# A change to a kernel

A Trainium2 kernel in raw Bass. Each change is traced through the code before it is run; then its result is given, and at the end why.

## The inputs

From the reference program:

~~~python
kernel_name = 'mk_audio_tower_d1_tok_audfeat256_r4_a49ae5'
~~~

The reference program's inputs, by name, type and shape:

~~~text
x: float32 [32, 4, 250]
L0_tok_W1: float32 [64, 4]
L0_tok_b1: float32 [64]
L0_tok_W2: float32 [64, 64]
L0_tok_b2: float32 [64]
L0_tok_W3: float32 [64, 4]
L0_tok_b3: float32 [64]
L0_tok_W4: float32 [64, 64]
L0_tok_b4: float32 [64]
L0_attn_e: float32 [4, 512, 64]
L0_attn_p: float32 [512, 64]
L0_attn_ln_scale: float32 [64]
L0_attn_W_q: float32 [8, 64, 64]
L0_attn_W_k: float32 [8, 64, 64]
L0_attn_W_v: float32 [8, 64, 64]
L0_attn_W_o: float32 [64, 512]
L0_attn_gamma: float32 [1, 8, 1, 1]
L0_ffn_gate_w: float32 [64, 16]
L0_ffn_gate_b: float32 [16]
L0_ffn_w1: float32 [16, 64, 128]
L0_ffn_b1: float32 [16, 128]
L0_ffn_w2: float32 [16, 128, 64]
L0_ffn_b2: float32 [16, 64]
L0_ffn_gamma: float32 [64]
L0_ffn_beta: float32 [64]
~~~

## The kernel

This version passes the check below. Parts that the changes do not touch are left out, as marked.

~~~python
from contextlib import ExitStack
import numpy as np
import concourse.bass as bass
from concourse import mybir
ALU = mybir.AluOpType
ACT = mybir.ActivationFunctionType
AX = mybir.AxisListType
F32 = mybir.dt.float32
F32R = mybir.dt.float32r
BF16 = mybir.dt.bfloat16
ds = bass.ds
B, D_IN, L = 32, 4, 250
D = 64
H = 8
E = 16
F = 128
G = 16
R = 128 // E
STEPS = 8
T = L // 2
PAIRS = B // 2
C = 2 * L
CH = 4
NCHUNK = PAIRS * CH
LANES = 4
ROUNDS = 2
LP = PAIRS // (ROUNDS * LANES)
EPS = 1e-5
BIG = 3.0e38
PARTS = 3
XROWS = PARTS * PARTS * D_IN
AROWS = XROWS + PARTS
HALF = 64
XK = HALF + AROWS
ONES2 = 1.0019378662109375
Q_ROW, ONE_ROW, K_ROW, S_ROWS = 64, 80, 96, 112
C_IDENT = 0
C_W1, C_W2, C_MS1, C_MS2 = 128, 129, 130, 131
C_IND = 132
C_II = C_IND + H
C_COLS = C_II + D
def constants():
# ... lines 43 to 53 left out
    c[:, C_II:C_II + D] = np.tile(np.eye(D), (2, 1))
# ... lines 55 to 58 left out
def build(nc, cst, xin, xparts, aw1, aw2, cw1, cw2, w24, wqT, wkT, wvT, woT, wq, wk, gam, lns,
          gw, gb, w1, b1, w2, b2, fg, fb, out):
    with ExitStack() as ctx:
        def sb(name, shape, dt=F32):
            return ctx.enter_context(nc.sbuf_tensor(name, shape, dt))
        def sem(name):
            return ctx.enter_context(nc.semaphore(name))
        def f32(ap):
            return ap.bitcast(F32)
        bank = [ctx.enter_context(nc.psum_tensor(f"bank{i}", [128, 512], F32)) for i in range(8)]
# ... lines 69 to 107 left out
        def phase(*tensors):
            with ExitStack() as scope:
                return [[scope.enter_context(nc.sbuf_tensor(f"{name}{j}", shape, dt)) for j in range(n)]
                        for name, n, shape, dt in tensors]
# ... lines 112 to 154 left out
        def full(t):
            return t[tuple(slice(None) for _ in t.shape)]
        def gate_count(p, n):
            first = min(n, 13) + max(0, n - 16)
            return n if p == 0 else GATE + (p - 1) * (GATE - 3) + first
        def wait(eng, s, value):
            if not (isinstance(value, int) and value <= 0):
                eng.wait_ge(s, value)
        W_LOADS = [(wqv_sb[0:64, :, :], wqT), (wko_sb[0:64, :, :], wkT),
                   (wqv_sb[64:128, :, :], wvT), (wko_sb[64:128, :, :], woT)]
        A_LOADS = [(c_sb, cst), (aw1_sb, aw1), (aw2_sb, aw2), (cw1_sb, cw1), (cw2_sb, cw2),
                   (w24_sb, w24), (gam_sb, gam)]
        B_LOADS = [(wraw[:, 0, :], wq), (wraw[:, 1, :], wk), (lns_sb, lns), (gw_sb, gw), (gb_sb, gb),
                   (w1_sb, w1), (b1_sb, b1), (w2_sb, w2), (b2raw, b2), (fg_sb, fg), (fb_sb, fb)]
        def steps(step, first):
            for p in range(first, PAIRS + 2):
                step(p, p % 2, 0 <= p - 2, 0 <= p - 1 < PAIRS, p < PAIRS, p + 1 < PAIRS)
        def first_step(p):
            return p == 1
        def lane_step(t):
            return t % LANES, t // LANES
        def unit_of(t):
            return FIRST_UNITS.index(t) if t in FIRST_UNITS else None
        def lane_out(j):
            return bank[2 * j + 1][0:T, :].rearrange("p (c a d) -> p a c d", c=CH, a=2)
        def tokens_a(j, i):
            return h_all[:, 2 * LANES * CH * i:2 * LANES * CH * (i + 1), :]\
                .rearrange("p (a k c) d -> p a k c d", a=2, k=LANES)[:, :, j, :, :]
        def is_g(k):
            return k >= 8 and k % 2 == 0
        def units(v):
            return range(0) if v == 0 else range(3 * (v - 1), 3 * v) if v < 3 else range(2 * v, 2 * v + 2)
        def valid(q):
            return 0 <= q < PAIRS
        def wait_read(eng, q, g):
            n_act = sum(k <= g for k in ACT_GROUPS)
            if g in ACT_GROUPS:
                wait(eng, c_relu, len(ACT_GROUPS) * q + n_act)
            else:
                wait(eng, c_gated, (G - len(ACT_GROUPS)) * q + g + 1 - n_act)
        def wait_gated(eng, q, g):
            if g in ACT_GROUPS:
                wait(eng, c_gatep, len(ACT_GROUPS) * q + sum(k <= g for k in ACT_GROUPS))
            else:
                wait_read(eng, q, g)
        def up_bank(g):
            return bank[4 + g % 4]
# ... lines 202 to 209 left out
            def replicate(dst, half, rev, p0, n, s, d0):
                cols = slice(p0 * C, (p0 + n) * C)
                src = xparts[rev, :, :].rearrange("p (d c) -> (p d) c", d=D_IN)[:, cols]
                sp.dma_start(dst[half:half + XROWS, d0 * C:(d0 + n) * C],
                             src.unsqueeze(1).to_broadcast([PARTS * D_IN, PARTS, n * C])).then_inc(s, 16)
# ... lines 215 to 222 left out
            def duplicate(p, j, u):
                sp.wait_ge(b_ev, 16 * p + 9 + 2 * u)
                for a in range(2):
                    sp.dma_start(f32(m1[j][64 - 64 * a:128 - 64 * a, 2 * u + a, :]),
                                 f32(m1[j][64 * a:64 * a + 64, 2 * u + a, :])).then_inc(b_dup[u], 16)
            def step_b(p, j, old2, old, new, ln):
                if new:
                    duplicate(p, j, 0)
                    duplicate(p, j, 1)
                    sp.wait_ge(b_s2, p + 1)
                    wait(sp, b_sc, 16 * (p - 1))
                    for k in range(2):
                        sp.dma_start(f32(m2[j][ONE_ROW + k:ONE_ROW + k + 1, :, :]),
                                     f32(s2[j][Q_ROW + k * H:Q_ROW + (k + 1) * H, :])).then_inc(b_row, 16)
                    duplicate(p, j, 2)
                    duplicate(p, j, 3)
# ... lines 239 to 247 left out
            def done(ins):
                count[0] += 1
                ins.then_inc(s_prepg, 1)
                gp.wait_ge(s_prepg, count[0])
# ... lines 252 to 297 left out
            def wide(t):
                return t.unsqueeze(2).to_broadcast([T, CH, D])
            def centred(p, s_out):
                gp.tensor_tensor(hc[:, :, :], h_all[:, ds(p * CH, CH), :], wide(aggr[:, :, 0]), ALU.subtract)\
                    .then_inc(s_out, 1)
# ... lines 303 to 361 left out
            def gate_group(q, g):
                n = len(ACT_GROUPS) * q + ACT_GROUPS.index(g)
                gp.wait_ge(c_relu, n + 1)
                gp.wait_ge(c_wbs, q + 1)
                wait(gp, c_dn, 8 * q + g // 2 - 3)
                gp.tensor_tensor(gated[g % 8][:, :], relu_sb[n % 3][:, :], wb[q % 2][:, :], ALU.mult).then_inc(c_gatep, 1)
            def c_total(q):
                gp.wait_ge(c_yl, q + 1)
                gp.wait_ge(c_yh, q + 1)
                wait(gp, c_f, q)
                gp.tensor_tensor(y_moe[:, :], y_low[:, :], y_high[:, :], ALU.add).then_inc(c_y, 1)
# ... lines 373 to 385 left out
            def step_c(p):
                c_scales(p + 1)
                for n, g in enumerate(ACT_GROUPS):
                    if valid(p - 1):
                        gate_group(p - 1, g)
                    if n == 2 and valid(p - 2):
                        c_total(p - 2)
                    if n in (3, 4) and valid(p - 3):
                        c_result(p - 3, n - 3)
# ... lines 395 to 397 left out
        def _(act):
# ... lines 399 to 405 left out
            def evac(j, i, k):
                act.wait_ge(a_mm[j], i * STEPS + k + 1)
                ps = bank[2 * j][:, 0:C].rearrange("p (b l) -> p b l", b=2)
                if k < STEPS - 1:
                    act.activation(st_a[j][:, :, 1:L + 1], ps, ACT.Relu).then_inc(a_sa[j], 1)
                else:
                    wait(act, a_c[j], i)
                    act.activation(sh0[j][0:64, :, 1:L], ps[0:64, :, 0:L - 1], ACT.Relu)
                    act.activation(sh1[j][64:128, :, 0:L - 1], ps[64:128, :, L - 2::-1], ACT.Relu)\
                        .then_inc(a_sa[j], 1)
# ... lines 416 to 428 left out
            def round_b(p, j):
                act.wait_ge(b_xt, p + 1)
                wait(act, b_s1, p)
                act.activation(rnd1[:, :], bank[0][:, 0:C], ACT.Copy).then_inc(b_rnd, 1)
                wait(act, b_sc, 16 * (p - 1))
                act.activation(s2[j][0:64, :], bank[0][0:64, 0:C], ACT.Copy).then_inc(b_rnd, 1)
            def round_rows(p):
                act.wait_ge(b_qt, p + 1)
                wait(act, b_s2, p)
                act.activation(rnd2[64:S_ROWS, :], bank[0][64:S_ROWS, 0:C], ACT.Copy).then_inc(b_rnd2, 1)
# ... lines 439 to 453 left out
            def first_pair(t):
                if t == FIRST_TOKENS:
                    act.wait_ge(s_prepg, PREP_G)
                    act.wait_ge(b_xt, 1)
                    act.activation(rnd1[:, :], bank[0][:, 0:C], ACT.Copy).then_inc(b_rnd, 1)
                    act.wait_ge(b_rnd, 1)
                    act.activation(s2[0][0:64, :], f32(rnd1[0:64, :]), ACT.Copy).then_inc(b_rnd, 1)
                k = unit_of(t)
                if k is not None:
                    unit(0, 0, k, bank[2 * lane_step(t - 1)[0]])
                if t == FIRST_ROWS:
                    round_rows(0)
            act.wait_ge(s_prepg, PREP_GA)
# ... lines 467 to 469 left out
            def evac_y(p, b):
                act.wait_ge(b_pv, 8 * p + 4 * b + 4)
                wait(act, b_f, p)
                act.activation(y_att[b][:, :], bank[1][:, 0:L], ACT.Copy).then_inc(b_y, 1)
            def step_b(p, j, old2, old, new, ln):
                def exps(v, c):
                    n = 2 * v + c
                    act.wait_ge(b_sc, 16 * (p - 1) + n + 1)
                    wait(act, b_pv, 8 * (p - 1) + v - 3)
                    act.activation(prob[v % PROBS][:, :, c, :], bank[5 + n % 3][0:T, 0:C].rearrange("p (h l) -> p h l", h=2),
                                   ACT.Exp).then_inc(b_exp, 1)
# ... lines 481 to 500 left out
            def start_c(v):
                if v == 0:
                    normed(0)
                    tokens_c(0)
                else:
                    slot_c(0, v - 1)
            def step_b_tail(p, j, old2, old, new, ln):
                if p == PAIRS + 1:
                    evac_y(p - 2, 1)
                else:
                    step_b(p, j, old2, old, new, ln)
            def tokens_c(q):
                act.wait_ge(c_xt, q + 1)
                act.activation(cs1[q % 3][:, :], bank[2][:, 0:C], ACT.Copy).then_inc(c_s1, 1)
            def normed(q):
                act.wait_ge(c_inv, 3 * q + 3)
                wait(act, c_xt, q)
                wait(act, c_half, q - 3)
                for c in range(CH):
                    last = act.activation(cxn[q % 4][:, c, :, :], h_all[:, q * CH + c, :].unsqueeze(1).to_broadcast([T, 2, D]),
                                          ACT.Identity, bias=cnb[:, 0, c:c + 1], scale=cinv[:, 0, c:c + 1])
                last.then_inc(c_hn, 1)
            def result(q):
                act.wait_ge(c_inv, 3 * (q + 4) + 3)
                wait(act, c_gres, 2 * q - 1)
                for c in range(CH):
                    last = act.activation(yz[:, 0, c, :], yt[:, c, :], ACT.Identity, bias=cnb[:, 1, c:c + 1],
                                          scale=cinv[:, 1, c:c + 1])
                last.then_inc(c_yz, 1)
            def slot_c(p, v):
                q = p - 1
                if v == 3 and valid(p - 2):
                    act.wait_ge(c_dn, 8 * (p - 2) + 8)
                    wait(act, c_y, p - 2)
                    act.activation(y_low[:, :], bank[0][:, 0:C], ACT.Copy).then_inc(c_yl, 1)
                    act.activation(y_high[:, :], bank[1][:, 0:C], ACT.Copy).then_inc(c_yh, 1)
                if v == 4 and valid(p):
                    act.wait_ge(c_gate, gate_count(p, GATE_D))
                    if p == 0:
                        act.activation(top[:, 7, :], top[:, 6, :], ACT.Exp).then_inc(c_e, 1)
                    else:
                        act.activation(top[:, 9, :], top[:, 6, :], ACT.Sigmoid, scale=-1.0)
                        act.activation(top[:, 10, :], top[:, 6, :], ACT.Sigmoid).then_inc(c_e, 1)
                for g in (2 * v, 2 * v + 1):
                    if valid(q) and g in ACT_GROUPS:
                        n = len(ACT_GROUPS) * q + ACT_GROUPS.index(g)
                        act.wait_ge(c_up, 8 * q + v + 1)
                        wait(act, c_gatep, n - 2)
                        act.activation(relu_sb[n % 3][:, :], up_bank(g)[:, 0:C], ACT.Relu, bias=b1_sb[:, g:g + 1])\
                            .then_inc(c_relu, 1)
                if v == 1 and valid(p + 1):
                    normed(p + 1)
                if v == 5 and valid(p - 3):
                    result(p - 3)
                if v == 3 and valid(p + 1):
                    tokens_c(p + 1)
                if v == 6 and valid(p):
                    act.wait_ge(c_wt, p + 1)
                    wait(act, c_gated, (G - len(ACT_GROUPS)) * (p - 1))
                    wait(act, c_gatep, len(ACT_GROUPS) * (p - 1))
                    act.activation(wb[p % 2][:, :], bank[3][:, 0:C], ACT.Copy).then_inc(c_wbs, 1)
# ... lines 562 to 567 left out
        def _(dve):
            count = [0]
            def done(ins):
                count[0] += 1
                ins.then_inc(s_prep, 1)
                dve.wait_ge(s_prep, count[0])
# ... lines 574 to 592 left out
            def weights():
                dve.tensor_scalar(g2[:, :], gam_sb[:, :], 2.0, None, ALU.mult)
                dve.tensor_scalar(gneg[:, :], gam_sb[:, :], -1.0, None, ALU.mult)
                done(dve.tensor_scalar(cap_lo[:, :], gam_sb[:, :], 0.0, None, ALU.is_lt))
                done(dve.tensor_scalar(cap_hi[:, :], cap_lo[:, :], BIG, 1.0, ALU.mult, ALU.add))
                dve.wait_ge(s_wprod, 1)
                dve.tensor_tensor(wraw[:, 2, :].rearrange("p (h d) -> p h d", h=H),
                                  bank[6][:, :].rearrange("p (h d) -> p h d", h=H),
                                  g2[:, :].unsqueeze(2).to_broadcast([128, H, D]), ALU.mult)
                done(dve.tensor_copy(wraw[:, 3, :], bank[7][:, :]))
                assert count[0] == PREP_W
            def evac(j, i, k):
                dve.wait_ge(a_mm[j], i * STEPS + k + 1)
                ps = bank[2 * j + 1][:, 0:C].rearrange("p (b l) -> p b l", b=2)
                if k < STEPS - 1:
                    dve.tensor_scalar(st_b[j][:, :, 1:L + 1], ps, 0.0, None, ALU.max).then_inc(a_sb[j], 1)
                else:
                    wait(dve, a_c[j], i)
                    dve.tensor_scalar(sh1[j][0:64, :, 1:L], ps[0:64, :, 0:L - 1], 0.0, None, ALU.max)
                    dve.tensor_scalar(sh0[j][64:128, :, 0:L - 1], ps[64:128, :, L - 2::-1], 0.0, None, ALU.max)\
                        .then_inc(a_sb[j], 1)
# ... lines 614 to 626 left out
            def norm(p, s_ln):
                norm_stats(p, s_ln)
                norm_aggr(p, s_ln)
            def norm_stats(p, s_ln):
                for c in range(CH):
                    last = dve.bn_stats(stats[:, c, :], h_all[:, ds(p * CH + c, 1), :])
                last.then_inc(s_ln, 1)
            def norm_aggr(p, s_ln):
                dve.wait_ge(s_ln, 2 * p + 1)
                wait(dve, b_xn if s_ln is b_ln else c_hn, p)
                dve.memset(spare[:, :], 0.0)
                for c in range(CH):
                    last = dve.bn_aggr(aggr[:, c, :], stats[:, c, :])
                last.then_inc(s_ln, 1)
            def stack_b(p, j):
                dve.wait_ge(b_rnd, 2 * p + (2 if p else 1))
                wait(dve, b_sc, 16 * (p - 1))
                dve.scalar_tensor_tensor(s1[j][:, :], f32(rnd1[:, :]), c_sb[:, C_MS1:C_MS1 + 1],
                                         bank[0][:, 0:C], ALU.mult, ALU.add).then_inc(b_s1, 1)
            def stack_rows(p, j):
                dve.wait_ge(b_rnd2, p + 1)
                dve.scalar_tensor_tensor(s2[j][64:S_ROWS, :], f32(rnd2[64:S_ROWS, :]),
                                         c_sb[64:S_ROWS, C_MS2:C_MS2 + 1], bank[0][64:S_ROWS, 0:C],
                                         ALU.mult, ALU.add).then_inc(b_s2, 1)
            def square_sum(p, n):
                if n == 0:
                    wait(dve, b_qkw, 2 * p)
                dve.wait_ge(b_sum, 8 * p + n + 1)
                dve.tensor_reduce(qk[:, n // 2, n % 2, :], sq2[n % 2][:, :, :], AX.X, ALU.add).then_inc(b_red, 1)
            def low_part(p, j, k, src):
                dve.wait_ge(b_ev, 16 * p + k + 1)
                for a in range(2):
                    rows, h = slice(64 * a, 64 * a + 64), k - 8 + a
                    last = dve.tensor_tensor(m2[j][0:64, h, :], src[rows, 0:C], f32(m1[j][rows, h, :]), ALU.subtract)
                last.then_inc(b_gl, 1)
            def first_pair(t):
                if t == FIRST_NORM:
                    dve.wait_ge(a_h[0], 1)
                    norm(0, b_ln)
                if t == FIRST_TOKENS:
                    stack_b(0, 0)
                k = unit_of(t - 2)
# ... lines 669 to 671 left out
                if k is not None and is_g(k):
                    low_part(0, 0, k, bank[2 * lane_step(t - 2)[0]])
                if t == FIRST_ROWS:
                    stack_rows(0, 0)
                if t == SECOND_NORM:
                    dve.wait_ge(a_h[1], 1)
                    norm(1, b_ln)
# ... lines 679 to 685 left out
            def residual(p, k):
                rows = h_all[:, ds(p * CH, CH), :]
                part = bank[0][0:T, :].rearrange("p (c a d) -> p c a d", c=CH, a=2)[:, :, k, :]
                if k == 0:
                    dve.wait_ge(b_f, p + 1)
                    dve.tensor_tensor(z2[:, :, :], part, rows, ALU.add).then_inc(b_half, 1)
                else:
                    dve.wait_ge(b_half, p + 1)
                    dve.tensor_tensor(rows, part, z2[:, :, :], ALU.add).then_inc(b_res, 1)
            def step_b(p, j, old2, old, new, ln):
                def caps(v, hh):
                    h = (2 * v + hh) % H
                    dve.wait_ge(b_exp, 16 * (p - 1) + 2 * v + 2)
                    part = prob[v % PROBS][:, hh, :, :]
                    dve.tensor_scalar(part, part, cap_hi[0:T, h:h + 1], cap_lo[0:T, h:h + 1], ALU.min, ALU.max)\
                        .then_inc(b_cap, 1)
                def unit(k):
                    if 2 <= k < 10:
                        square_sum(p, k - 2)
                    if is_g(k):
                        low_part(p, j, k, bank[2 + k % 3])
# ... lines 707 to 733 left out
            def start_c(v):
                if 0 < v < 7:
                    for g in (2 * v - 2, 2 * v - 1):
                        group_c(0, g)
            def c_stats(q):
                for c in range(CH):
                    last = dve.bn_stats(stats[:, c, :], h_all[:, q * CH + c, :])
                last.then_inc(c_ln, 1)
            def c_aggr(q):
                dve.wait_ge(c_ln, 2 * q + 1)
                wait(dve, c_inv, 3 * q)
                for c in range(CH):
                    last = dve.bn_aggr(cagg[:, 0, c, :], stats[:, c, :])
                last.then_inc(c_ln, 1)
            def step_b_tail(p, j, old2, old, new, ln):
                if p == PAIRS + 1:
                    pass
                else:
                    step_b(p, j, old2, old, new, ln)
            def gate_step(p, n):
                def done(ins):
                    ins.then_inc(c_gate, 1)
                def wide(t):
                    return t.unsqueeze(2).to_broadcast([T, CH, E])
# ... lines 758 to 798 left out
            def fused(q, g):
                dve.wait_ge(c_up, 8 * q + g // 2 + 1)
                dve.wait_ge(c_wbs, q + 1)
                wait(dve, c_dn, 8 * q + g // 2 - 3)
                dve.scalar_tensor_tensor(gated[g % 8][:, :], up_bank(g)[:, 0:C], nb1[:, g:g + 1], wb[q % 2][:, :],
                                         ALU.max, ALU.mult).then_inc(c_gated, 1)
            def with_input(q, k):
                part = bank[2][0:T, :].rearrange("p (c a d) -> p c a d", c=CH, a=2)[:, :, k, :]
                if k == 0:
                    dve.wait_ge(c_f, q + 1)
                    dve.wait_ge(c_hn, q + 1)
                    dve.tensor_tensor(yh[:, :, :], part, cxn[q % 4][:, :, 0, :], ALU.add).then_inc(c_half, 1)
                else:
                    dve.wait_ge(c_half, q + 1)
                    wait(dve, c_yz, q)
                    dve.tensor_tensor(yt[:, :, :], part, yh[:, :, :], ALU.add).then_inc(c_yt, 1)
            def result(q):
                dve.wait_ge(c_yt, q + 1)
                wait(dve, c_inv, 3 * (q + 4))
                for c in range(CH):
                    last = dve.bn_stats(stats2[:, c, :], yt[:, c, :])
                last.then_inc(c_fin, 1)
                dve.wait_ge(c_fin, 2 * q + 1)
                for c in range(CH):
                    last = dve.bn_aggr(cagg[:, 1, c, :], stats2[:, c, :])
                last.then_inc(c_fin, 1)
            GATE_AT_0 = {2: (0,), 3: (1, 2, 3), 4: (4, 5, 6), 5: (7, 8, 9), 6: (10, 11), 7: (12, 13, 14), 8: (15, 16),
                         9: (17,)}
            GATE_AT = {2: (0,), 3: (1, 2, 3), 4: (4, 5, 6), 5: (7, 8, 9), 6: (10, 11), 7: (12, 16), 8: (17,)}
# ... lines 828 to 854 left out
        def _(pe):
# ... lines 856 to 863 left out
            def xterms(j, i, k):
                p0 = (2 * i * LANES + j) * C
                p1, q = p0 + LANES * C, (i * LANES + j) * C
                lo, hi = slice(0, AROWS), slice(HALF, XK)
                a, b = bank[2 * j], bank[2 * j + 1]
                x1 = xw[:, q:q + C] if k % 2 else xa[:, p1:p1 + C]
                pe.matmul(a[0:64, 0:C], acw[lo, 0, :], xa[lo, p0:p0 + C], start=True, stop=k == 0)
                pe.matmul(b[64:128, 0:C], acw[hi, 0, :], xa[hi, p0:p0 + C], start=True, stop=k == 0)
                pe.matmul(a[64:128, 0:C], acw[lo, 0, :], x1[lo, :], start=True, stop=k == 0)
                return pe.matmul(b[0:64, 0:C], acw[hi, 0, :], x1[hi, :], start=True, stop=k == 0)
            def states(j):
                lo, hi = slice(0, 64), slice(64, 128)
                for src, cols in ((st_a[j], lo), (st_b[j], hi)):
                    for rows, dst in ((lo, bank[2 * j]), (hi, bank[2 * j + 1])):
                        last = pe.matmul(dst[cols, 0:C].rearrange("p (b l) -> p b l", b=2), w24_sb[rows, 0, :],
                                         src[rows, :, 0:L], start=False, stop=True)
                return last
            def bank_free(j, i, k):
                t = k * LANES + j - 3
                if i == ROUNDS - 1 and t == FIRST_TOKENS:
                    pe.wait_ge(b_s1, 1)
                if i == ROUNDS - 1 and t == FIRST_ROWS:
                    pe.wait_ge(b_s2, 1)
                n = unit_of(t)
                if i == ROUNDS - 1 and n is not None:
                    if is_g(n):
                        pe.wait_ge(b_gl, (n - 8) // 2 + 1)
                    else:
                        pe.wait_ge(b_ev, n + 1)
# ... lines 893 to 937 left out
            def tokens_b(p):
                pe.wait_ge(b_xn, p + 1)
                wait(pe, b_s2, p)
                for c in range(CH):
                    last = pe.transpose(bank[0][:, c * T:(c + 1) * T],
                                        xn[:, c, :, :].rearrange("p a d -> p (a d)"), ident[0:T, 0:T])
                last.then_inc(b_xt, 1)
            def rows_b(p):
                pe.wait_ge(b_qkw, 2 * p + 2)
                wait(pe, b_res, p - 1)
                for c in range(CH):
                    last = pe.transpose(bank[0][0:S_ROWS, c * T:(c + 1) * T], qkw[:, c, :], ident[0:T, 0:T])
                last.then_inc(b_qt, 1)
            def project(j, k, dst):
                c, q = (k // 2, k % 2) if k < 8 else ((k - 8) // 2, 2)
                for hi_lo, first in ((0, True), (1, False)):
                    if not is_g(k):
                        w = (wqku_hi, wqku_lo)[hi_lo]
                        last = pe.matmul(dst[0:T, :], s1[j][:, c * T:(c + 1) * T], w[:, q, :],
                                         start=first, stop=not first)
                    else:
                        w = (wg_hi, wg_lo)[hi_lo]
                        last = pe.matmul(dst[:, 0:C], w[:, (k - 8) * 64:(k - 6) * 64],
                                         s1[j][:, :], start=first, stop=not first)
                last.then_inc(b_pj, 1)
            def first_pair(t):
                k = unit_of(t)
                if k is not None or t in (FIRST_TOKENS, FIRST_ROWS):
                    lane, step = lane_step(t - 1)
                    pe.wait_ge(a_sa[lane], (ROUNDS - 1) * STEPS + step + 1)
                if t == FIRST_TOKENS:
                    assert lane == 0
                    pe.wait_ge(s_prepg, PREP_G)
                    tokens_b(0)
                if t == FIRST_ROWS:
                    assert lane == 0
                    rows_b(0)
                if k is not None:
                    if k == 0:
                        pe.wait_ge(b_s1, 1)
                    project(0, k, bank[2 * lane])
            for i in range(ROUNDS):
                body_a(i)
            def products(p, v, jj, hh):
                b = v // 4
                if hh == 0:
                    pe.wait_ge(b_cap, 16 * p + 2 * v + 2)
                    if v == 0:
                        pe.wait_ge(b_ev, 16 * (p + 1))
                    if v % 4 == 0:
                        wait(pe, b_y, 2 * p + b)
                h = (2 * v + hh) % H
                for c in range(2):
                    last = pe.matmul(bank[1][64 * c:64 * c + 64, 0:L], u_sb[jj][:, 2 * b + c, h * D:(h + 1) * D],
                                     prob[v % PROBS][:, hh, c, :], start=h == 0, stop=h == H - 1)
                if hh == 1:
                    last.then_inc(b_pv, 1)
            def fold_b(p):
                pe.wait_ge(b_y, 2 * p + 2)
                for c in range(CH):
                    last = pe.transpose(bank[0][0:T, c * 128:(c + 1) * 128],
                                        y_att[c // 2][:, (c % 2) * T:(c % 2 + 1) * T], ident)
                last.then_inc(b_f, 1)
            def step_b(p, j, old2, old, new, ln):
                o = 1 - j
                def scores(v, c):
                    b, hp, n = v // 4, v % 4, 2 * v + c
                    wait(pe, b_exp, 16 * (p - 1) + (n - 2 if n > 2 else (0, -2, -1)[n]))
                    if n < 8 and c == 0:
                        pe.wait_ge(b_gl, 4 * (p - 1) + hp + 1)
                        pe.wait_ge(b_dup[hp], 32 * p)
                    cols = slice((2 * b + c) * T, (2 * b + c + 1) * T)
                    ps = bank[5 + n % 3][0:T, 0:C].rearrange("p (h l) -> p h l", h=2)
                    pe.matmul(ps, s1[o][:, cols], m1[o][:, 2 * hp:2 * hp + 2, b * L:(b + 1) * L],
                              start=True, stop=False)
                    pe.matmul(ps, s2[o][:, cols], m2[o][:, 2 * hp:2 * hp + 2, b * L:(b + 1) * L],
                              start=False, stop=True).then_inc(b_sc, 1)
                def unit(k):
                    if k < 3:
                        wait(pe, b_ev, 16 * p)
                        wait(pe, b_gl, 4 * p)
                    elif is_g(k - 3):
                        pe.wait_ge(b_gl, 4 * p + (k - 11) // 2 + 1)
                    else:
                        pe.wait_ge(b_ev, 16 * p + k - 2)
                    if k == 0:
                        pe.wait_ge(b_s1, p + 1)
                    project(j, k, bank[2 + k % 3])
                if first_step(p):
                    for n in range(LANES):
                        pe.wait_ge(a_h[n], ROUNDS)
                for v in range(8):
                    if new and v == 0 and not first_step(p):
                        tokens_b(p)
                    if old and v == 0:
                        pe.wait_ge(b_row, 32 * p)
                    rest = list(units(v)) if new else []
                    for c in range(2):
                        if old:
                            scores(v, c)
                        if rest:
                            unit(rest.pop(0))
                    for k in rest:
                        unit(k)
                    for n in (v - 2, v - 1) if v % 2 == 0 else ():
                        for hh in range(2):
                            if v == 0 and old2:
                                products(p - 2, n + 8, j, hh)
                            if v > 0 and old:
                                products(p - 1, n, o, hh)
                    if old2 and v == 1:
                        if new:
                            pe.wait_ge(b_s1, p + 1)
                        fold_b(p - 2)
                    if new and v == 5:
                        rows_b(p)
                    if p == PAIRS:
                        start_c(v)
            def start_c(v):
                if v == 0:
                    pe.wait_ge(b_ev, 16 * PAIRS)
                    tokens_c(0)
                else:
                    slot_c(0, v - 1)
            def step_b_tail(p, j, old2, old, new, ln):
                if p == PAIRS + 1:
                    for n in (6, 7):
                        for hh in range(2):
                            products(p - 2, n, j, hh)
                else:
                    step_b(p, j, old2, old, new, ln)
            LO, HI = slice(0, 64), slice(64, 128)
            def up(q, v):
                if v == 0:
                    pe.wait_ge(c_s1, q + 1)
                for g in (2 * v, 2 * v + 1):
                    wait_read(pe, *((q, g - 4) if g >= 4 else (q - 1, g + 12)))
                for cols in (LO, HI):
                    for g, rows in ((2 * v, LO), (2 * v + 1, HI)):
                        last = pe.matmul(up_bank(g)[cols, 0:C], w1_sb[rows, g, cols], cs1[q % 3][rows, :],
                                         start=True, stop=True)
                last.then_inc(c_up, 1)
            def extra(q):
                pe.wait_ge(c_wbs, q + 1)
                for cols, part in ((LO, slice(0, L)), (HI, slice(L, C))):
                    for rows, y in ((LO, bank[0]), (HI, bank[1])):
                        pe.matmul(y[cols, part], b2f[rows, :], wb[q % 2][rows, part], start=False, stop=False,
                                  skip_group_check=True)
            def down(q, v):
                if v == 0 and q == 0:
                    pe.wait_ge(b_res, PAIRS)
                for g in (2 * v, 2 * v + 1):
                    wait_gated(pe, q, g)
                for rows, y, copied in ((LO, bank[0], c_yl), (HI, bank[1], c_yh)):
                    if v == 0:
                        wait(pe, copied, q)
                    for g, cols in ((2 * v, LO), (2 * v + 1, HI)):
                        last = pe.matmul(y[cols, 0:C], w2_sb[rows, g, :], gated[g % 8][rows, :],
                                         start=v == 0, stop=v == 7, skip_group_check=True)
                last.then_inc(c_dn, 1)
            def logits(p):
                pe.wait_ge(c_s1, p + 1)
                wait(pe, c_wbs, p)
                for c in range(CH):
                    for lo, hi in ((0, 64), (64, T)):
                        last = pe.matmul(bank[3][lo:hi, c * E:(c + 1) * E], cs1[p % 3][LO, c * T + lo:c * T + hi],
                                         gw_sb[:, :], start=True, stop=True)
                last.then_inc(c_lg, 1)
            def tokens_c(q):
                pe.wait_ge(c_hn, q + 1)
                wait(pe, c_yt, q - 3)
                for c in range(CH):
                    last = pe.transpose(bank[2][:, c * T:(c + 1) * T],
                                        cxn[q % 4][:, c, :, :].rearrange("p a d -> p (a d)"), ident[0:T, 0:T])
                last.then_inc(c_xt, 1)
            def weights_c(p):
                pe.wait_ge(c_gate, gate_count(p, GATE))
                wait(pe, c_wbs, p)
                for c in range(CH):
                    last = pe.transpose(bank[3][:, c * T:(c + 1) * T],
                                        wtok[:, c, :, :].rearrange("p e r -> p (e r)"), ident[0:T, 0:T])
                last.then_inc(c_wt, 1)
            def fold_c(q):
                pe.wait_ge(c_y, q + 1)
                pe.wait_ge(c_s1, min(q + 4, PAIRS))
                for c in range(CH):
                    last = pe.transpose(bank[2][0:T, c * 128:(c + 1) * 128], y_moe[:, c * T:(c + 1) * T], ident)
                last.then_inc(c_f, 1)
            def slot_c(p, v):
                if valid(p - 1):
                    up(p - 1, v)
                if p == 1 and v == 1:
                    fold_b(PAIRS - 1)
                if v == 0 and valid(p):
                    logits(p)
                if v == 3:
                    if valid(p + 1):
                        tokens_c(p + 1)
                if v == 6:
                    if valid(p):
                        weights_c(p)
                    if valid(p - 2):
                        fold_c(p - 2)
                if v < 3 and valid(p - 2):
                    down(p - 2, v + 5)
                if v >= 3 and valid(p - 1):
                    down(p - 1, v - 3)
                if v == 3 and valid(p - 1):
                    extra(p - 1)
            steps(step_b_tail, 1)
            slot_c(0, 7)
            for p in range(1, PAIRS + 2):
                for v in range(8):
                    slot_c(p, v)
SPLIT = 4
FIRST_NORM, FIRST_TOKENS, FIRST_ROWS, SECOND_NORM = 3, 13, 25, 21
FIRST_UNITS = (15, 16, 17, 18, 19, 20, 21, 22, 23, 24, 26, 27, 28, 29, 30, 31)
PREP_A = 5
PREP_W = 8
PREP_GX = 4
PREP_GA = PREP_GX + 6 * LANES
PREP_G = PREP_GA + 36
GATE_D = 9
PROBS = 4
ACT_GROUPS = (1, 4, 6, 9, 12, 14)
GATE = 18
def kernel(**inputs):
    import concourse.bacc as bacc
    from concourse.bass_utils import run_bass_kernel_spmd
    def a(name):
        return np.asarray(inputs[name])
    def rows(x, n):
        return np.broadcast_to(x[None], (n,) + x.shape)
    def stacked(w, bias, halves):
        o = np.zeros((XK, D), np.float32)
        for r in range(halves):
            if w is not None:
                o[r * HALF:r * HALF + XROWS] = np.tile(np.repeat(w.T, PARTS, axis=0), (PARTS, 1))
            o[r * HALF + XROWS:r * HALF + AROWS] = bias
        return o
    x = a("x").transpose(1, 0, 2).reshape(D_IN * B, L)
    W2T, W4T = a("L0_tok_W2").T, a("L0_tok_W4").T
    w_q, w_k, w_v = a("L0_attn_W_q"), a("L0_attn_W_k"), a("L0_attn_W_v")
    qT, kT, vT = (w.transpose(2, 0, 1) for w in (w_q, w_k, w_v))
    oT = a("L0_attn_W_o").reshape(D, H, D).transpose(2, 1, 0)
    w1 = a("L0_ffn_w1").reshape(E, D, G, R)
    arrays = {
        "cst": constants(),
        "xin": np.stack([x, x[:, ::-1]], axis=1),
        "aw1": stacked(a("L0_tok_W1"), a("L0_tok_b1"), 2),
        "aw2": stacked(None, a("L0_tok_b2"), 2),
        "cw1": stacked(a("L0_tok_W3"), a("L0_tok_b3"), 1),
        "cw2": stacked(None, a("L0_tok_b4"), 1),
        "w24": np.stack([np.tile(W2T, (2, 1)), np.tile(W4T, (2, 1))], axis=1),
        "wqT": np.concatenate([qT, qT], axis=2),
        "wkT": kT,
        "wvT": np.concatenate([vT, vT], axis=2),
        "woT": oT,
        "wq": np.tile(w_q.transpose(1, 0, 2).reshape(D, H * D), (2, 1)),
        "wk": np.tile(w_k.transpose(1, 0, 2).reshape(D, H * D), (2, 1)),
        "gam": rows(a("L0_attn_gamma").reshape(H), 128),
        "lns": rows(a("L0_attn_ln_scale"), T),
        "gw": a("L0_ffn_gate_w"),
        "gb": rows(a("L0_ffn_gate_b"), T),
        "w1": np.tile(w1.transpose(1, 2, 0, 3).reshape(D, G, 128), (2, 1, 1)),
        "b1": a("L0_ffn_b1").reshape(E, G, R).transpose(0, 2, 1).reshape(128, G),
        "w2": a("L0_ffn_w2").reshape(E, G, R, D).transpose(0, 2, 1, 3).reshape(128, G, D),
        "b2": np.repeat(a("L0_ffn_b2"), R, axis=0),
        "fg": rows(a("L0_ffn_gamma"), T),
        "fb": rows(a("L0_ffn_beta"), T),
    }
    nc = bacc.Bacc("TRN2", target_bir_lowering=False, num_devices=1)
    ins, args = {}, {}
    for name, v in arrays.items():
        v = np.ascontiguousarray(v)
        ins[f"in_{name}"] = v
        args[name] = nc.dram_tensor(f"in_{name}", v.shape, mybir.dt.from_np(v.dtype), kind="ExternalInput").ap()
    out = nc.dram_tensor("out", (B, L, D), F32, kind="ExternalOutput").ap()
    xparts = nc.dram_tensor("xparts", (2, PARTS, D_IN * B * L), BF16, kind="Internal").ap()
    build(nc, **args, xparts=xparts, out=out)
    r = run_bass_kernel_spmd(nc, [ins], core_ids=[0])
    return r.results[0]["out"]
~~~

## The check

Each version is built for the chip and then run in the instruction-level simulator with its race detector on. The run must end, and the outputs must be finite and agree with the reference within bounds. A version can fail by a data race, a semaphore race, a deadlock, NaN or inf, wrong values, a read of memory that it has not written, or a refusal by the build. The simulator fills memory that was never written with NaN and refuses most reads of bytes that still belong to an earlier tile.

## Change 1, to the kernel above

~~~diff
--- before.py
+++ after.py
@@ -1150,8 +1150,8 @@
                 for v in range(8):
                     slot_c(p, v)
 SPLIT = 4
-FIRST_NORM, FIRST_TOKENS, FIRST_ROWS, SECOND_NORM = 3, 13, 25, 21
-FIRST_UNITS = (15, 16, 17, 18, 19, 20, 21, 22, 23, 24, 26, 27, 28, 29, 30, 31)
+FIRST_NORM, FIRST_TOKENS, FIRST_ROWS, SECOND_NORM = 0, 9, 21, 17
+FIRST_UNITS = (11, 12, 13, 14, 15, 16, 17, 18, 19, 20, 22, 23, 24, 25, 26, 27)
 PREP_A = 5
 PREP_W = 8
 PREP_GX = 4
~~~

### Trace

1. The diff has one hunk of two lines.
- Line 1: `FIRST_NORM` 3→0, `FIRST_TOKENS` 13→9, `FIRST_ROWS` 25→21, `SECOND_NORM` 21→17. It touches the `first_pair` hooks on PE, ACT and DVE, `bank_free`, `bank[0]`, `a_h`, `a_sa`, `b_s1`, `b_s2`, `b_ln`, `b_xn`.
- Line 2: every entry of `FIRST_UNITS` drops by 4 (11..20, 22..27). It touches `unit_of`, the banks `bank[2 * lane]`, `b_pj`, `b_ev`, `b_gl`.

2. Lanes and banks. `lane_step(t)` is `t % LANES, t // LANES`. A shift by 4 keeps the lane and lowers the step by one. `FIRST_TOKENS - 1 = 8` gives lane 0, step 2; `FIRST_ROWS - 1 = 20` gives lane 0, step 5. Both `assert lane == 0` hold. Unit 0 at t=11 uses lane 2, step 2, `bank[4]`; unit 8 at t=19 uses lane 2, `bank[4]`; unit 15 at t=27 uses lane 2, step 6, `bank[4]`. Previously t=15, 23, 31 gave lane 2 each time, so the banks are unchanged.

3. Is the borrowed bank free before `project` writes it? `pe.wait_ge(a_sa[lane], (ROUNDS - 1) * STEPS + step + 1)`: for t=11, `a_sa[2] >= 11`, the ACT evacuation of round 1, step 2 of `bank[4]`. For t=9, `a_sa[0] >= 11` before `tokens_b(0)` writes `bank[0]`. The value follows t, so this side closes.

4. Is the bank released before the lane writes it again? `bank_free` computes `t = k * LANES + j - 3`. For j=2, k=3: t=11, unit 0, `b_ev >= 1`. For j=0, k=3: t=9, `b_s1 >= 1`; `stack_b` waits on `b_rnd >= 1`, so ACT's read of `bank[0]` is covered too. For j=0, k=6: t=21, `b_s2 >= 1`. For j=2, k=5: t=19, n=8, `is_g`, `b_gl >= 1`. In `step_a` the largest t reachable is 28 (j=3, k=7); all units now lie at or below 27, so each has its wait. Previously the waits for the units at 29, 30, 31 fell past the last step, in `outputs`.

5. Can those waits form a cycle? DVE handles a G unit late: `k = unit_of(t - 2)`, `low_part` at t+2. PE waits for it at slot t+3. For unit 8: project at PE slot 19, ACT `unit` at 19, DVE `low_part` at 21 after its evacuations up to slot 21, which need only `a_mm` up to slot 21; PE waits at slot 22. No loop. The last G unit, 14, sits at t=26, DVE slot 28, PE wait at slot 29 (j=1, k=7): `b_gl >= 4`. All within 0..31.

6. `rows_b(0)` at t=21 waits `b_qkw >= 2`, which depends on the `square_sum` reductions of units 0..7 (t=11..18, DVE hooks two slots later, 13..20). The spacing to `FIRST_ROWS` is the same as before, and no dependency points back at a slot after 21 in the printed lines.

7. `FIRST_NORM` moves by 3, to 0. DVE runs `dve.wait_ge(a_h[0], 1)` then `norm(0, b_ln)`. Can `a_h[0] >= 1` depend on a DVE or PE instruction issued after slot 0 of round 1? `a_h[0]` marks lane 0's round-0 tokens in `h_all`; `step_b` waits `a_h[n] >= ROUNDS`, so one increment per round. `lane_out(j)` is `bank[2 * j + 1]`, which round 1, step 0 of the same lane overwrites through `xterms` (`b = bank[2 * j + 1]`). So round 0's output matmuls for lane 0 are issued, and the bank is read out, before lane 0's first round-1 matmul. DVE's evacuation at slot 0 waits `a_mm[0] >= 9`, which lies behind that read-out. The lines that increment `a_h` and the place where `first_pair(t)` is called (`body_a`, `step_a`, `outputs`) are left out, so the exact position of the increment cannot be set down. The printed bank reuse puts the read-out ahead of round 1's slot 0, which argues against a cycle.

8. `SECOND_NORM` at 17: `a_h[1] >= 1` is long met. `norm_stats(1)` overwrites `stats`, which `norm_aggr(0)` read at slot 0, with `b_ln` at 2 on completion. `norm_aggr(1)` waits `b_ln >= 3` and `b_xn >= 1`, so `aggr` is not overwritten before `xn` for pair 0 is formed. `b_xn >= 1` is also needed by `tokens_b(0)` at t=9, earlier than 17.

9. Moved reads of prepared data. PE and ACT wait `s_prepg >= PREP_G` at `FIRST_TOKENS`, inside the hook, so the wait moves with it. `wqku_hi`, `wg_hi` and the `weights()` reads of `bank[6]`, `bank[7]` are prepared in lines left out; unit 0 now runs in step 2 of round 1 instead of step 3, still after all of round 0, which itself reuses `bank[6]` and `bank[7]` and so follows `weights()`. `m1` and `s2` come from `phase`, whose calls are left out; whether they alias phase-A tensors is not printed, and the hooks already ran inside round 1 while those tensors were live.

10. Weighing. Every hook except `FIRST_NORM` shifts by one whole step, keeping lanes, banks and relative spacing, and PE's `a_sa[lane]` wait is computed from t. No fault follows from the printed lines. The riskiest new access is `project` writing `bank[2 * lane]` one step earlier, closed by the `a_sa[lane]` wait and by `bank_free`. The remaining doubt is a deadlock at `dve.wait_ge(a_h[0], 1)` in slot 0, whose producer is unprinted. The forecast is a pass.

Verdict before the run: it passes the check (chance of passing: 68 in 100).

### Result

The version passed the check. It also gave the right result on a Trainium2 chip.

## Why change 1 passed

A near version deadlocked:

~~~text
DeadlockException: Deadlock detected!
simulate(): machine quiescent with 27 timeline(s) still parked — deadlock:
  core 0 I-2135: parked on SemWait { wait: SyncWait { sync_type: semaphore, id: 151, ant_name: Some("b_pj"), wait_mode: sem_ge_imm, wait_value: Some(1), wait_reg: None }, receive_overhead_ns: 8 }
  core 0 I-4821: parked on SemWait { wait: SyncWait { sync_type: semaphore, id: 114, ant_name: Some("a_mm0"), wait_mode: sem_ge_imm, wait_value: Some(12), wait_reg: None }, receive_overhead_ns: 7 }
[cut]
~~~

From that version to this one:

~~~diff
--- before.py
+++ after.py
@@ -1151,5 +1151,5 @@
                     slot_c(p, v)
 SPLIT = 4
-FIRST_NORM, FIRST_TOKENS, FIRST_ROWS, SECOND_NORM = 3, 13, 25, 21
+FIRST_NORM, FIRST_TOKENS, FIRST_ROWS, SECOND_NORM = 0, 9, 21, 17
 FIRST_UNITS = (11, 12, 13, 14, 15, 16, 17, 18, 19, 20, 22, 23, 24, 25, 26, 27)
 PREP_A = 5
~~~

The tightest place is PE's hook `first_pair`. For unit 0 it runs `pe.wait_ge(b_s1, 1)`. `b_s1` comes from `stack_b(0, 0)`, which waits on `b_rnd`. That comes from ACT's copy after `act.wait_ge(b_xt, 1)`, and `b_xt` comes from PE's own `tokens_b(0)` at `FIRST_TOKENS`.

The deciding rule comes from the code: `FIRST_TOKENS` must not lie after `FIRST_UNITS[0]`, because PE cannot issue `tokens_b(0)` while it is parked on an earlier wait. Here 9 precedes 11, the same gap of two as 13 and 15. Slots 9 and 21 also stay out of `FIRST_UNITS`, so `bank[0]` has one borrower at each.

The near version had units from 11 with `FIRST_TOKENS` still 13. By the code, PE stops at slot 11 on `b_s1`, two slots short of `tokens_b(0)`; the printed part of the message does not show that wait. The two printed waits fit. I-2135 waits for `b_pj` 1, the increment of the first `project`; it is likely ACT's `unit` at slot 11. I-4821 waits for `a_mm0` 12, which is `i * STEPS + k + 1` with i=1, k=3, slot 12; it is likely DVE's `evac`, waiting on matmuls that PE never reached.

The trace in hindsight. Step 10 decided it: the shift keeps lanes, banks and spacing. No step traced `pe.wait_ge(b_s1, 1)` at unit 0, the wait behind the near version's cycle.

Step 5 is false: "DVE `low_part` at 21" and "DVE slot 28". Unit 8 is projected into `bank[4]`, and `bank[2 * lane_step(t - 2)[0]]` gives `bank[4]` at t=20 but `bank[6]` at t=21. Unit 14 (`bank[2]`) falls at slot 27. `k` is likely reassigned in left-out lines.

Steps 6, 7 and 9 rested on left-out lines. The run settles step 7's doubt: `dve.wait_ge(a_h[0], 1)` at slot 0 did not deadlock. For step 9's doubt, the detector reported no race on `m1`, `s2`.

To carry over. When constants move hooks between slots of a hand-synchronised schedule, follow each hook's wait back through the other engines to its first producer. If that producer is on the waiting engine, check that its slot still comes earlier.
